# A change to a kernel

A Trainium2 kernel in raw Bass. Each change is traced through the code before it is run; then its result is given, and at the end why.

## The inputs

From the reference program:

~~~python
kernel_name = 'mk_seq_preln_d1_jaxref_r2_d8caa2'
_drawn_inputs = setup_inputs
def setup_inputs(seed: int=0):
    np.random.seed(seed)
    _w = jnp.asarray
    def _L0_attn_setup():
        import jax, jax.numpy as jnp
        import numpy as np
        EMBED_DIM = 512
        NUM_HEADS = 16
        HEAD_DIM = EMBED_DIM // NUM_HEADS
        FEATURE_EPS = 1e-06
        DEN_EPS = 1e-06
        key = jax.random.key(seed)
        k_x, k_qw, k_qb, k_ow, k_ob = jax.random.split(key, 5)
        b, l = (2, 1024)
        x = jax.random.normal(k_x, (b, l, EMBED_DIM), dtype=jnp.float32)
        s = 1.0 / np.sqrt(EMBED_DIM)
        qkv_w = jax.random.uniform(k_qw, (3 * EMBED_DIM, EMBED_DIM), minval=-s, maxval=s, dtype=jnp.float32)
        qkv_b = jax.random.uniform(k_qb, (3 * EMBED_DIM,), minval=-s, maxval=s, dtype=jnp.float32)
        out_w = jax.random.uniform(k_ow, (EMBED_DIM, EMBED_DIM), minval=-s, maxval=s, dtype=jnp.float32)
        out_b = jax.random.uniform(k_ob, (EMBED_DIM,), minval=-s, maxval=s, dtype=jnp.float32)
        return {'x': x, 'qkv_w': qkv_w, 'qkv_b': qkv_b, 'out_w': out_w, 'out_b': out_b}
    _L0_attn_in = _L0_attn_setup()
    def _L0_ffn_setup():
        import jax, jax.numpy as jnp
        import numpy as np
        EPS = 1e-05
        key = jax.random.key(seed)
        kx, kw, kb = jax.random.split(key, 3)
        B, S, K, N = (8, 4096, 512, 512)
        x = jax.random.normal(kx, (B, S, K), dtype=jnp.float32)
        W = jax.random.normal(kw, (N, K), dtype=jnp.float32) * 0.02
        weight_scale = jnp.maximum(jnp.max(jnp.abs(W), axis=1, keepdims=True) / 127.0, EPS)
        weight_int8 = jnp.clip(jnp.round(W / weight_scale), -128, 127).astype(jnp.int8)
        bias = jax.random.normal(kb, (N,), dtype=jnp.float32) * 0.01
        return {'x': x, 'weight_int8': weight_int8, 'weight_scale': weight_scale, 'bias': bias}
    _L0_ffn_in = _L0_ffn_setup()
    _d = {'L0_attn_x': _L0_attn_in['x'], 'L0_attn_qkv_w': _L0_attn_in['qkv_w'], 'L0_attn_qkv_b': _L0_attn_in['qkv_b'], 'L0_attn_out_w': _L0_attn_in['out_w'], 'L0_attn_out_b': _L0_attn_in['out_b'], 'L0_ffn_weight_int8': _L0_ffn_in['weight_int8'], 'L0_ffn_weight_scale': _L0_ffn_in['weight_scale'], 'L0_ffn_bias': _L0_ffn_in['bias']}
    _x0 = _d['L0_attn_x']
    _d['L0_attn_x'] = jax.random.normal(jax.random.fold_in(jax.random.key(seed), 1), (8, 1024, 512), dtype=_x0.dtype)
    del _x0
    return _d
def setup_inputs(seed=0):
    import zlib
    import numpy as np
    out = dict(_drawn_inputs(seed))
    spreads = {}
    factors = {'L0_attn_qkv_b': 3.677, 'L0_ffn_bias': 6.282}
    for name, (base, spread) in spreads.items():
        noise = np.random.default_rng([zlib.crc32(name.encode()), seed]).standard_normal(out[name].shape)
        drawn = base * np.exp(spread * noise) if base else spread * noise
        out[name] = jnp.asarray(drawn.astype(out[name].dtype))
    for name, factor in factors.items():
        out[name] = (out[name] * factor).astype(out[name].dtype)
    return out
~~~

## The kernel

This version passes the check below. Parts that the changes do not touch are left out, as marked.

~~~python
from contextlib import ExitStack
import numpy as np
import concourse.bass as bass
from concourse import mybir
ALU = mybir.AluOpType
ACT = mybir.ActivationFunctionType
AX = mybir.AxisListType
F32 = mybir.dt.float32
F32R = mybir.dt.float32r
BF16 = mybir.dt.bfloat16
F16 = mybir.dt.float16
I8 = mybir.dt.int8
I32 = mybir.dt.int32
P = 128
LN_EPS = 1e-05
FEATURE_EPS = 1e-06
DEN_EPS = 1e-06
SCALE_EPS = 1e-05
INT8_MAX = 127.0
SMALLEST = 1e-30
SCALE_FLOOR = 1e-20
EXPONENT_BITS = 0x7F800000
ROUND_MAGIC = 12582912.0
def build(nc, x, qkv_wt, qkv_b, qk_b, out_wt, out_b, ffn_wt, ffn_scale, ffn_bias, out):
    B, L, E = x.shape
    HEADS = 16
    D = E // HEADS
    EC = E // P
    CHUNK = P
    CB = L // CHUNK
    GROUP = 2
    GT = GROUP * CHUNK
    N = B * CB
    HG = HEADS // 4
    QK = 2 * HG
# ... lines 36 to 41 stand in the diff
    LEAD = 4 * GROUP
    LN_STEPS = 5
    WEIGHT_ORDER = (1, 0, 2)
    SCALE_STEPS = 4
    FEATURE_STEPS = 3
    VALUE_STEPS = 4
    SCALE_AT = (SCALE_STEPS, 2 * SCALE_STEPS + FEATURE_STEPS, 3 * SCALE_STEPS + FEATURE_STEPS)
    FEATURES_AT = (SCALE_STEPS + FEATURE_STEPS, 3 * SCALE_STEPS + 2 * FEATURE_STEPS)
    VALUES_AT = FEATURES_AT[1] + VALUE_STEPS
    HALF = E // P // 2
    FIRST_UNITS = (HG, HG - 1)
    BIAS_STEPS = 10
    BIAS_PARTS = (0, P // 2, 3 * P // 4)
    OUT_STEPS = 6
    X_TOP = 2.0 ** 4
    W_TOP = 2.0 ** 10
    QK_TOP = X_TOP * W_TOP
    WV_TOP = 2.0 ** 5
    V_TOP = X_TOP * WV_TOP
    V_ONE = 2.0 ** 9
    AT_TOP = 2.0 ** 14
    OUT_TOP = 2.0 ** 10
    SCORE_TOP = 2.0 ** 13
    SCORE_FACTOR = SCORE_TOP / (D * QK_TOP ** 2)
# ... lines 66 to 68 left out
    with ExitStack() as top:
        def sem(name):
            return top.enter_context(nc.semaphore(name))
        def buf(stack, name, shape, dt=F32):
            return stack.enter_context(nc.sbuf_tensor(name, shape, dt))
        ident = buf(top, "ident", [P, P])
        ident_bf = buf(top, "ident_bf", [P, P], BF16)
        ident_half = buf(top, "ident_half", [P, P], F16)
# ... lines 77 to 83 left out
        w_hi = buf(top, "w_hi", [P, EC, 3 * E], F16)
        w_lo = buf(top, "w_lo", [P, EC, 3 * E], F16)
# ... lines 86 to 118 left out
        xt_hi_done = sem("xt_hi_done")
        xt_lo_done = sem("xt_lo_done")
        qk_ready = sem("qk_ready")
        qk_done = sem("qk_done")
        qk_eps_done = sem("qk_eps_done")
        v_ready = sem("v_ready")
        v_done = sem("v_done")
        sc_ready = sem("sc_ready")
        sc_copied = sem("sc_copied")
        sc_low = sem("sc_low")
        masked = sem("masked")
        v_hi_done = sem("v_hi_done")
        v_lo_done = sem("v_lo_done")
        bias_squared = sem("bias_squared")
        squares_ready = [[sem(f"squares_ready{n}{h}") for h in range(2)] for n in range(3)]
        sums_ready = sem("sums_ready")
        sums_read = sem("sums_read")
        bounds_ready = sem("bounds_ready")
        power_step = sem("power_step")
        ident_half_ready = sem("ident_half_ready")
        kt_ready = sem("kt_ready")
        kn_done = sem("kn_done")
        o_ready = sem("o_ready")
# ... lines 142 to 147 stand in the diff
        own_head_ready = sem("own_head_ready")
        s_hi_done = sem("s_hi_done")
        s_lo_done = sem("s_lo_done")
        at_ready = sem("at_ready")
        at_hi_done = sem("at_hi_done")
        at_lo_done = sem("at_lo_done")
        op_ready = sem("op_ready")
        x1_ready = sem("x1_ready")
        stats2_ready = sem("stats2_ready")
        x1_read = sem("x1_read")
        batch_stats = sem("batch_stats")
        def upto(c, per=1, k=None):
            return c * per + (per if k is None else k)
        def updates_state(c):
            return 0 <= c < N and c % CB < CB - 1
        def updates(c):
            return c - c // CB
        with ExitStack() as one:
            wo_hi = buf(one, "wo_hi", [P, EC, E], F16)
            wo_lo = buf(one, "wo_lo", [P, EC, E], F16)
            qk_bias = buf(one, "qk_bias", [P, QK])
            qk_bias_scaled = buf(one, "qk_bias_scaled", [P, QK])
            v_bias = buf(one, "v_bias", [P, E])
            o_bias = buf(one, "o_bias", [P, E])
            xn = buf(one, "xn", [P, GROUP, E])
            stats = buf(one, "stats", [P, GROUP, 6])
            mv = buf(one, "mv", [P, GROUP, 2])
            ve = buf(one, "ve", [P, GROUP])
            sq = buf(one, "sq", [P, GROUP])
            r0 = buf(one, "r0", [P, GROUP])
            t0 = buf(one, "t0", [P, GROUP])
            t1 = buf(one, "t1", [P, GROUP])
            t2 = buf(one, "t2", [P, GROUP])
            rstd = buf(one, "rstd", [P, GROUP])
            xt_hi = buf(one, "xt_hi", [P, 2, EC, GT], F16)
            xt_lo = buf(one, "xt_lo", [P, 2, EC, GT], F16)
# ... lines 184 to 191 stand in the diff
            qk_hi = buf(one, "qk_hi", [P, 2, QK, GT], F16)
            qk_lo = buf(one, "qk_lo", [P, 2, QK, GT], F16)
            stack = buf(one, "stack", [P, 2, 2, HEADS, GT], F16)
            slab = stack[:, :, :, :, :].rearrange("p b a h t -> p (b a h t)")
            stage = [slab.bitcast(F32)[:, at * EC * E:(at + 1) * EC * E].rearrange("p (c n) -> p c n", c=EC) for at in (2, 1, 3)]
            spare = x1_ring[:, :, :].rearrange("p t n -> p (t n)")
            wo_stage = spare[:, 0:EC * E].rearrange("p (c n) -> p c n", c=EC)
            wo_squares = spare.bitcast(BF16)[:, 8 * E:12 * E].rearrange("p (c n) -> p c n", c=EC)
            bias_row = spare[0:1, 4 * E:7 * E]
            bias_squares = spare.bitcast(BF16)[0:1, 14 * E:17 * E]
            squares = [spare.bitcast(BF16)[:, (18 + 4 * n) * E:(22 + 4 * n) * E].rearrange("p (c n) -> p c n", c=EC) for n in range(3)]
            ffn_i8 = slab.bitcast(I32)[:, 0:E].rearrange("p (c n) -> p c n", c=EC)
            ones_bf = buf(one, "ones_bf", [P, P], BF16)
            sums = buf(one, "sums", [P, 4])
            bounds = buf(one, "bounds", [P, 4])
            largest = buf(one, "largest", [P, 3])
            powers = buf(one, "powers", [P, 3])
            inverse = buf(one, "inverse", [P, 3])
            qk_scale = buf(one, "qk_scale", [P, 2])
            w_scale = buf(one, "w_scale", [P, 3])
            wo_bound = buf(one, "wo_bound", [P, 1])
            wo_power = buf(one, "wo_power", [P, 1])
            wo_inverse = buf(one, "wo_inverse", [P, 1])
            wo_scale = buf(one, "wo_scale", [P, 1])
            out_unscale = buf(one, "out_unscale", [P, 1])
            eps_scaled = buf(one, "eps_scaled", [P, 2])
            a_scale = buf(one, "a_scale", [P, 1])
            v_scale = buf(one, "v_scale", [P, 1])
            den_eps = buf(one, "den_eps", [P, 1])
            v_bias_scaled = buf(one, "v_bias_scaled", [P, E])
            kn = buf(one, "kn", [P, 2, HG, P], F16)
            state = buf(one, "state", [P, HG, 4, VW])
            own_head = buf(one, "own_head", [P, HG, 4, VW])
            s_own = buf(one, "s_own", [P, HG, 4, VW])
            s_hi = buf(one, "s_hi", [P, 2, HG, 4, VW], F16)
            s_lo = buf(one, "s_lo", [P, 2, HG, 4, VW], F16)
# ... lines 228 to 233 stand in the diff
            recent_stats = buf(one, "recent_stats", [P, CB, 4])
            def bank(name, shape):
# ... lines 236 to 243 stand in the diff
                     ("kt", 0), ("qk", 7), ("xt", 0), ("v", 0))
            unit_bank = {u: n % 2 for n, u in enumerate(UNITS)}
            sum_banks = [o[:, 0, :], o[:, 1, :], st[:, :]]
            score_banks = [sc[:, i, :, :].rearrange("p g n -> p (g n)") for i in range(2)]
            first_banks = [unit[:, 0, :], unit[:, 1, :], score_banks[0], score_banks[1], o[:, 0, :], o[:, 1, :],
                           misc[:, :], score_banks[0]]
            second_banks = [score_banks[1], o[:, 0, :]]
            block = one.enter_context(nc.Block())
            @block.sync
            def _(sp):
                def load_x(c):
                    sp.dma_start(xs[:, c, :], x_t[c]).then_inc(x_loaded[c], 16)
                load_x(0)
                load_x(1)
                for n in WEIGHT_ORDER:
                    for h in range(2):
                        sp.dma_start(stage[n][:, HALF * h:HALF * (h + 1), :],
                                     qkv_wt[HALF * h * P:HALF * (h + 1) * P, n * E:(n + 1) * E].rearrange("(c p) n -> p c n", p=P)
                                     ).then_inc(w_loaded[n][h], 16)
                for c in range(GROUP, AHEAD):
                    load_x(c)
                sp.dma_start(v_bias[:, :], qkv_b[2 * E:3 * E].partition_broadcast(P)).then_inc(consts_loaded[1], 16)
                sp.dma_start(o_bias[:, :], out_b.partition_broadcast(P)).then_inc(consts_loaded[2], 16)
# ... lines 267 to 282 left out
                def stack_part(g, kq, n, since=1):
# ... lines 284 to 286 left out
                    units = slice(kq * HG, (kq + 1) * HG)
# ... lines 288 to 292 left out
                    for r in range(4):
                        sp.dma_start(stack[s * D:(s + 1) * D, g % 2, kq, r * HG:(r + 1) * HG, :],
                                     src[r * D:(r + 1) * D, g % 2, units, :]).then_inc(stacked[kq][g % 2], 16)
# ... lines 296 to 310 left out
                for t in range(RING):
                    if t == RING // 2:
                        sp.wait_ge(o_ready, upto(N - 1, 2))
# ... lines 314 to 317 left out
            def _(pool):
# ... lines 319 to 329 left out
                def add_bias(c, since=AHEAD):
# ... lines 331 to 333 left out
                    pool.tensor_tensor(xs[:, c % CB, :], xs[:, c % CB, :], o_bias[:, :], ALU.add).then_inc(xb_ready, 1)
                def refine_rstd(g, since=3):
# ... lines 336 to 343 left out
                    pool.tensor_scalar(t2[:, :], t1[:, :], -0.5 * X_TOP, 1.5 * X_TOP, ALU.mult, ALU.add).then_inc(ln_step, 1)
# ... lines 345 to 353 left out
                def split_values(c, since=GROUP):
# ... lines 355 to 358 left out
                    pool.tensor_tensor(v_lo[at], v1[at], v_hi[at], ALU.subtract).then_inc(v_lo_done, 1)
                def mask(c, r):
# ... lines 361 to 364 left out
                    pool.affine_select(out=am_hi[:, c % 2, r, :, :], in_=am_hi[:, c % 2, r, :, :], compare_op=ALU.is_ge, fill=0.0,
                                       base=0, pattern=[[0, HG], [1, CHUNK]], channel_multiplier=-1)
                    pool.affine_select(out=am_lo[:, c % 2, r, :, :], in_=am_lo[:, c % 2, r, :, :], compare_op=ALU.is_ge, fill=0.0,
                                       base=0, pattern=[[0, HG], [1, CHUNK]], channel_multiplier=-1).then_inc(masked, 1)
# ... lines 369 to 383 left out
                pool.affine_select(out=own_head[:, :, :, :], in_=own_head[:, :, :, :], compare_op=ALU.is_ge, fill=0.0,
                                   base=0, pattern=[[0, HG], [-D, 4], [0, VW]], channel_multiplier=1).then_inc(own_head_ready, 1)
                pool.wait_ge(own_head_ready, 2)
                pool.affine_select(out=own_head[:, :, :, :], in_=own_head[:, :, :, :], compare_op=ALU.is_ge, fill=0.0,
                                   base=D - 1, pattern=[[0, HG], [D, 4], [0, VW]], channel_multiplier=-1).then_inc(own_head_ready, 1)
# ... lines 389 to 426 left out
            def _(pe):
# ... lines 428 to 434 left out
                def transpose_x(c, since=AHEAD, dst=None):
                    if not since <= c < N:
                        return
                    if dst is None:
                        dst = take_bank("xt", c % GROUP, xt_lo_done, upto(c))
                    pe.wait_ge(xn_ready, upto(c))
                    for i in range(EC):
                        mm = pe.transpose(dst[:, i * P:(i + 1) * P], xn[:, c % GROUP, i * P:(i + 1) * P], ident[:, :])
                    mm.then_inc(xt_ready, 1)
                def project_qk(g, i, since=None, dst=None):
                    if not (since if since is not None else 2 if i < FIRST_UNITS[0] else 1) <= g < N // GROUP:
                        return
                    f = ((i + HG) % QK) * P
                    if dst is None:
                        dst = take_bank("qk", i, qk_done, g * QK + i + 1)
# ... lines 450 to 452 left out
                    for n, (k, wp, xp) in enumerate(terms):
                        if g == 0 and i % HG == 0 and n % (3 * HALF) == 0:
                            pe.wait_ge(w_lo_done, 2 * (i // HG) + k // HALF + 1)
                        mm = pe.matmul(dst[:, 0:GT], wp[:, k, f:f + P], xp[:, g % 2, k, :],
                                       start=(n == 0), stop=(n == len(terms) - 1))
                    mm.then_inc(qk_ready, 1)
                def project_v(g, j, since=1):
                    if not since <= g < N // GROUP:
                        return
                    dst = take_bank("v", j, v_done, upto(GROUP * g + j))
                    terms = [(k, wp, xp) for k in range(EC) for wp, xp in ((w_hi, xt_hi), (w_lo, xt_hi), (w_hi, xt_lo))]
                    for n, (k, wp, xp) in enumerate(terms):
                        if g == 0 and j == 0 and n % (3 * HALF) == 0:
                            pe.wait_ge(w_lo_done, 4 + k // HALF + 1)
                        mm = pe.matmul(dst, xp[:, g % 2, k, j * P:(j + 1) * P], wp[:, k, 2 * E:3 * E],
                                       start=(n == 0), stop=(n == len(terms) - 1))
                    mm.then_inc(v_ready, 1)
                def place(c):
                    return c // GROUP % 2, slice(c % GROUP * P, (c % GROUP + 1) * P)
                def transpose_keys(c):
                    if not updates_state(c):
                        return
                    par, at = place(c)
                    dst = take_bank("kt", c % GROUP, kn_done, updates(c) + 1).bitcast(F16)
# ... lines 477 to 479 left out
                    for p, part in enumerate((qk_hi, qk_lo)):
                        for g in range(HG):
                            mm = pe.transpose(dst[:, (p * HG + g) * P:(p * HG + g + 1) * P], part[:, par, g, at], ident_half[:, :])
                    mm.then_inc(kt_ready, 1)
                def scores(c, r):
                    if not 0 <= c < N:
                        return
                    par, at = place(c)
                    if r == 0 and c % GROUP == 0:
                        pe.wait_ge(stacked[0][par], (c // (2 * GROUP) + 1) * STACK_DMAS * 16)
                        pe.wait_ge(stacked[1][par], (c // (2 * GROUP) + 1) * STACK_DMAS * 16)
                    if 4 * c + r >= 2:
                        pe.wait_ge(sc_low, 4 * c + r - 1)
                    for n in range(HG):
                        h = n * HG + r
                        mm = pe.matmul(sc[:, r % 2, n, :], stack[0:3 * D, par, 0, h, at], stack[0:3 * D, par, 1, h, at],
                                       start=True, stop=True)
                    mm.then_inc(sc_ready, 1)
                def transpose_attn(c):
                    if not 0 <= c < N:
                        return
                    pe.wait_ge(attn_ready, upto(c))
                    if c > 0:
                        pe.wait_ge(x1_ready, upto(c - 1))
                    else:
                        pe.wait_ge(wo_sums_read, 1)
                    for i in range(EC):
                        mm = pe.transpose(misc[:, i * P:(i + 1) * P],
                                          attn[:, 4 * i:4 * i + 4, :].rearrange("p h d -> p (h d)"), ident[:, :])
                    mm.then_inc(at_ready, 1)
                def project_out(c):
                    if not 0 <= c < N:
                        return
                    if c == 0:
                        pe.wait_ge(wo_lo_done, 1)
                    pe.wait_ge(at_lo_done, upto(c))
                    terms = [(k, wp, xp) for k in range(EC) for wp, xp in ((wo_hi, at_hi), (wo_lo, at_hi), (wo_hi, at_lo))]
                    for n, (k, wp, xp) in enumerate(terms):
                        mm = pe.matmul(misc[:, :], xp[:, k, :], wp[:, k, :], start=(n == 0), stop=(n == len(terms) - 1))
                    mm.then_inc(op_ready, 1)
                def outputs(c, half):
                    if not 0 <= c < N:
                        return
# ... lines 523 to 529 stand in the diff
                    if c % CB > 0:
                        pe.wait_ge(s_lo_done, updates(c))
                        for i in range(2):
                            g = 2 * half + i
                            for qp, sp_ in ((qk_hi, s_hi), (qk_hi, s_lo), (qk_lo, s_hi)):
                                pe.matmul(o[:, half, i * 4 * VW:(i + 1) * 4 * VW], qp[:, par, HG + g, at],
                                          sp_[:, (c - 1) % 2, g, :, :].rearrange("p h w -> p (h w)"),
                                          start=clear, stop=False, skip_group_check=True)
# ... lines 538 to 548 stand in the diff
                        return
                    par, _at = place(c)
                    if half == 0:
                        pe.wait_ge(kn_done, updates(c) + 1)
                        pe.wait_ge(v_lo_done, upto(c))
                    if 2 * updates(c) + half > 0:
                        pe.wait_ge(s_added, 2 * updates(c) + half)
                    terms = ((0, v_hi), (0, v_lo), (1, v_hi))
# ... lines 557 to 564 stand in the diff
                def sum_squares(n):
                    dst = sum_banks[n]
                    for i in range(EC):
                        pe.wait_ge(squares_ready[n][i // HALF], 1)
                        pe.matmul(dst, ones_bf[:, :], squares[n][:, i, :], start=(i == 0), stop=False, skip_group_check=True)
                    pe.wait_ge(bias_squared, 1)
                    pe.matmul(dst, ones_bf[0:1, :], bias_squares[0:1, n * E:(n + 1) * E],
                              start=False, stop=True, skip_group_check=True).then_inc(sums_ready, 1)
                def first_unit(i):
                    if i == QK - 1:
                        pe.wait_ge(qk_done, 3)
                    project_qk(0, i, 0, None if i < 2 else first_banks[i])
                sum_squares(1)
                for c in range(GROUP):
                    transpose_x(c, 0)
                sum_squares(0)
                for i in range(3):
                    first_unit(i)
                sum_squares(2)
                for i in range(3, QK):
                    first_unit(i)
                project_v(0, 0, 0)
                pe.wait_ge(qk_done, 5)
                for c in range(GROUP, AHEAD):
# ... lines 589 to 592 left out
                for i in range(HG):
                    project_qk(1, i, 0)
                def sum_out_squares():
                    pe.wait_ge(wo_squared, 1)
                    for k in range(EC):
                        mm = pe.matmul(misc[:, :], ones_bf[:, :], wo_squares[:, k, :], start=(k == 0), stop=(k == EC - 1))
                    mm.then_inc(wo_sums_ready, 1)
# ... lines 600 to 638 left out
            def _(act):
# ... lines 640 to 646 left out
                def split_x(c, since=AHEAD, src=None):
                    if not since <= c < N:
                        return
                    if src is None:
# ... lines 651 to 655 left out
                    act.activation(xt_hi[:, c // GROUP % 2, :, c % GROUP * P:(c % GROUP + 1) * P],
                                   src.rearrange("p (c n) -> p c n", c=EC), ACT.Copy).then_inc(xt_hi_done, 1)
                def features(g, i, since=None, src=None):
                    if not (since if since is not None else 2 if i < FIRST_UNITS[1] else 1) <= g < N // GROUP:
                        return
                    f = (i + HG) % QK
# ... lines 662 to 664 left out
                    if src is None:
                        src = unit[:, unit_bank[("qk", i)], :]
                    act.activation(relu[:, i % 4, :], src[:, 0:GT], ACT.Relu, bias=qk_bias_scaled[:, f:f + 1]).then_inc(qk_done, 1)
                def split_qk(g, p, since=1):
# ... lines 669 to 676 left out
                    if g > 1:
                        act.wait_ge(o_ready, upto(GROUP * g - 3, 2))
# ... lines 679 to 682 left out
                def split_values(c, since=GROUP):
# ... lines 684 to 686 left out
                    if c >= AHEAD:
                        act.wait_ge(o_ready, upto(c - AHEAD, 2))
                        act.wait_ge(st_ready, 2 * updates(c - AHEAD + 1))
                    act.wait_ge(v_done, upto(c))
                    act.activation(v_hi[at], v1[at], ACT.Copy).then_inc(v_hi_done, 1)
                def copy_scores(c, r):
                    if not 0 <= c < N:
                        return
                    if r == 0 and c >= 2:
                        act.wait_ge(o_ready, upto(c - 2, 2))
                    act.wait_ge(sc_ready, upto(c, 4, r + 1))
                    act.activation(am_hi[:, c % 2, r, :, :], sc[:, r % 2, :, :], ACT.Copy, scale=SCORE_FACTOR).then_inc(sc_copied, 1)
                def copy_keys(c):
                    if not updates_state(c):
                        return
                    if updates(c) > 0:
                        act.wait_ge(st_ready, 2 * updates(c))
                    act.wait_ge(kt_ready, updates(c) + 1)
                    act.activation(kn[:, :, :, :], unit[:, unit_bank[("kt", c % GROUP)], :].bitcast(F16).rearrange(
                        "p (a g n) -> p a g n", a=2, g=HG), ACT.Copy).then_inc(kn_done, 1)
                def split_state(c):
                    if not updates_state(c):
                        return
                    if c > 0:
# ... lines 711 to 716 stand in the diff
                    act.wait_ge(at_ready, upto(c))
                    act.activation(at_hi[:, :, :], misc[:, :].rearrange("p (c n) -> p c n", c=EC), ACT.Copy).then_inc(at_hi_done, 1)
                def bound_out():
                    act.wait_ge(wo_sums_read, 1)
                    act.activation(wo_bound[:, :], sums[:, 3:4], ACT.Sqrt, scale=1.01).then_inc(wo_bound_ready, 1)
                def high_out():
                    act.wait_ge(out_step, OUT_STEPS)
                    act.activation(wo_hi[:, :, :], wo_stage, ACT.Copy, scale=wo_scale[:, 0:1]).then_inc(wo_hi_done, 1)
                def square_half(n, h):
                    act.wait_ge(w_loaded[n][h], 16)
                    own = slice(HALF * h, HALF * (h + 1))
                    act.activation(squares[n][:, own, :], stage[n][:, own, :], ACT.Square).then_inc(squares_ready[n][h], 1)
                def bound(n):
                    act.wait_ge(sums_read, WEIGHT_ORDER.index(n) + 1)
                    act.activation(bounds[:, n:n + 1], sums[:, n:n + 1], ACT.Sqrt, scale=2.0 * E * 1.01).then_inc(bounds_ready, 1)
                def high_half(n, h):
                    own = slice(HALF * h, HALF * (h + 1))
                    act.wait_ge(power_step, SCALE_AT[WEIGHT_ORDER.index(n)])
                    act.activation(w_hi[:, own, n * E:(n + 1) * E], stage[n][:, own, :], ACT.Copy,
                                   scale=w_scale[:, n:n + 1]).then_inc(w_hi_done, 1)
                act.wait_ge(consts_loaded[3], 16)
                act.activation(bias_squares, bias_row, ACT.Square).then_inc(bias_squared, 1)
                ln_root(0, 0)
# ... lines 740 to 750 left out
                act.activation(ident_half[:, :], ident[:, :], ACT.Copy).then_inc(ident_half_ready, 1)
                act.activation(ident_bf[:, :], ident[:, :], ACT.Copy).then_inc(ffn_w_ready, 1)
# ... lines 753 to 765 left out
                ln_root(1, 0)
                act.wait_ge(power_step, FEATURES_AT[1])
                features(0, 4, 0, first_banks[4])
                features(0, 5, 0, first_banks[5])
                split_qk(0, 2, 0)
                for c in range(GROUP, AHEAD):
                    split_x(c, 0, second_banks[c - GROUP])
                features(0, 6, 0, first_banks[6])
                features(0, 7, 0, first_banks[7])
                split_qk(0, 3, 0)
                act.wait_ge(qk_hi_done, PAIRS)
                act.wait_ge(w_lo_done, 2)
                for s, part in STACK_PARTS[1][0:2]:
                    for r in range(4):
                        act.dma_start(stack[s * D:(s + 1) * D, 0, 1, r * HG:(r + 1) * HG, :],
                                      qk_hi[r * D:(r + 1) * D, 0, HG:QK, :]).then_inc(stacked[1][0], 16)
                    features(1, s // 2, 0)
                    if s == 0:
                        ln_root(2, 0)
                for c in range(GROUP):
                    split_values(c, 0)
                features(1, 2, 0)
                for n in range(-LEAD, N + LEAD, GROUP):
                    g = n // GROUP
# ... lines 790 to 795 stand in the diff
                    features(g + 1, 1)
                    split_values(n)
                    split_values(n + 1)
                    features(g + 1, 2)
                    copy_scores(n, 0)
                    copy_scores(n, 1)
                    split_attn(n - 2)
                    split_qk(g + 1, 0)
                    features(g + 1, 3)
                    copy_scores(n, 2)
                    features(g + 1, 4)
                    split_qk(g + 1, 1)
                    features(g + 1, 5)
                    features(g + 1, 6)
                    ln_root(g + 2)
                    copy_scores(n, 3)
# ... lines 812 to 817 stand in the diff
                        bound_out()
                    split_qk(g + 1, 3)
                    copy_scores(n + 1, 0)
                    copy_scores(n + 1, 1)
                    split_attn(n - 1)
                    if n == 0:
                        high_out()
                act.wait_ge(sc_ready, upto(N - 3, 4))
                act.dma_start(ffn_i8, ffn_wt.rearrange("(c p) n -> p c n", p=P)).then_inc(consts_loaded[6], 16)
                act.wait_ge(consts_loaded[6], 16)
                act.activation(ffn_w[:, :, :], ffn_i8.bitcast(I8), ACT.Copy).then_inc(ffn_w_ready, 1)
            @block.vector
            def _(dve):
                def ln_moments(g, since=3):
                    if not since <= g < N // GROUP:
                        return
                    for c in (GROUP * g, GROUP * g + 1):
                        dve.wait_ge(x_loaded[c % CB], (c // CB + 1) * 16)
                        dve.bn_stats(stats[:, c % GROUP, :], xs[:, c % CB, :]).then_inc(ln_stats, 1)
                    for c in (GROUP * g, GROUP * g + 1):
                        dve.wait_ge(ln_stats, upto(c))
                        dve.nop(nofuse=True)
                        dve.bn_aggr(mv[:, c % GROUP, :], stats[:, c % GROUP, :]).then_inc(ln_mv, 1)
                    dve.wait_ge(ln_mv, upto(GROUP * g + 1))
                    dve.tensor_scalar(ve[:, :], mv[:, :, 1], LN_EPS, None, ALU.add).then_inc(ln_var, 1)
# ... lines 843 to 854 left out
                def split_x(c, since=AHEAD, src=None):
                    if not since <= c < N:
                        return
                    if src is None:
                        src = unit[:, unit_bank[("xt", c % GROUP)], :]
                    par, at = c // GROUP % 2, slice(c % GROUP * P, (c % GROUP + 1) * P)
                    dve.wait_ge(xt_hi_done, upto(c))
                    dve.tensor_tensor(xt_lo[:, par, :, at], src.rearrange("p (c n) -> p c n", c=EC),
                                      xt_hi[:, par, :, at], ALU.subtract).then_inc(xt_lo_done, 1)
                def finish_values(g, j, since=1):
# ... lines 865 to 869 left out
                    dve.tensor_tensor(v1[:, g % 2, j, :, 0:D],
                                      unit[:, unit_bank[("v", j)], :].rearrange("p (h d) -> p h d", h=HEADS),
                                      v_bias_scaled[:, :].rearrange("p (h d) -> p h d", h=HEADS), ALU.add).then_inc(v_done, 1)
                def split_scores(c, r):
# ... lines 874 to 876 left out
                    dve.scalar_tensor_tensor(out=am_lo[:, c % 2, r, :, :], in0=sc[:, r % 2, :, :], scalar=SCORE_FACTOR,
                                             in1=am_hi[:, c % 2, r, :, :], op0=ALU.mult, op1=ALU.subtract).then_inc(sc_low, 1)
# ... lines 879 to 882 left out
                    dve.tensor_tensor(at_lo[:, :, :], misc[:, :].rearrange("p (c n) -> p c n", c=EC),
                                      at_hi[:, :, :], ALU.subtract).then_inc(at_lo_done, 1)
                def residual(c):
                    if not 0 <= c < N:
                        return
                    dve.wait_ge(xb_ready, upto(c))
                    dve.wait_ge(op_ready, upto(c))
                    dve.scalar_tensor_tensor(out=xs[:, c % CB, :], in0=misc[:, :], scalar=out_unscale[:, 0:1], in1=xs[:, c % CB, :],
                                             op0=ALU.mult, op1=ALU.add).then_inc(x1_ready, 1)
                def x1_moments(c):
                    if not 0 <= c < N:
                        return
                    p = c % CB
                    dve.wait_ge(x1_ready, upto(c))
                    if c >= 2:
                        dve.wait_ge(x1_read, upto(c - 2))
                    dve.bn_stats(stats2[:, c % 2, :], xs[:, p, :]).then_inc(stats2_ready, 1)
                    dve.wait_ge(stats2_ready, upto(c))
                    dve.tensor_reduce(recent_stats[:, p, 2:3], xs[:, p, :], AX.X, ALU.max)
                    dve.bn_aggr(recent_stats[:, p, 0:2], stats2[:, c % 2, :])
                    dve.tensor_reduce(recent_stats[:, p, 3:4], xs[:, p, :], AX.X, ALU.min).then_inc(x1_read, 1)
                    if p == CB - 1:
                        dve.wait_ge(x1_read, upto(c))
                        dve.tensor_copy(all_stats[:, c // CB], recent_stats[:, :, :]).then_inc(batch_stats, 1)
                def normalise(c):
                    if not 0 <= c < N:
                        return
                    dve.wait_ge(o_ready, upto(c, 2))
                    dve.tensor_scalar(den[:, :, :], o[:, :, 0:HB * VW].rearrange("p a (h w) -> p a h w", w=VW)[:, :, :, D],
# ... lines 912 to 923 stand in the diff
                    dve.wait_ge(st_ready, 2 * updates(c) + half + 1)
                    if updates(c) > 0:
                        dve.wait_ge(s_masked, updates(c))
                    own = state[:, 2 * half:2 * half + 2, :, :].rearrange("p g h w -> p (g h w)")
                    new = st[:, 0:8 * VW]
                    if c % CB == 0:
                        ins = dve.tensor_scalar(own, new, SCORE_FACTOR, None, ALU.mult)
                    else:
                        ins = dve.scalar_tensor_tensor(out=own, in0=new, scalar=SCORE_FACTOR, in1=own, op0=ALU.mult, op1=ALU.add)
                    ins.then_inc(s_added, 1)
                n = [0]
                def step(ins):
                    n[0] += 1
                    ins.then_inc(power_step, 1)
                    dve.wait_ge(power_step, n[0])
                def square_half(k, h):
                    dve.wait_ge(w_loaded[k][h], 16)
                    own = slice(HALF * h, HALF * (h + 1))
                    dve.tensor_tensor(squares[k][:, own, :], stage[k][:, own, :], stage[k][:, own, :], ALU.mult).then_inc(squares_ready[k][h], 1)
                def largest_sum(k):
                    dve.wait_ge(sums_ready, WEIGHT_ORDER.index(k) + 1)
                    dve.tensor_reduce(sums[:, k:k + 1], sum_banks[k], AX.X, ALU.max).then_inc(sums_read, 1)
                def scale_weights(k):
                    dve.wait_ge(bounds_ready, WEIGHT_ORDER.index(k) + 1)
                    own = slice(k, k + 1)
                    if k < 2:
                        step(dve.tensor_scalar(largest[:, own], bounds[:, own], FEATURE_EPS, None, ALU.add))
# ... lines 951 to 956 left out
                def scale_features(k):
                    at = slice(k * HG, (k + 1) * HG)
# ... lines 959 to 963 left out
                def scale_values():
                    step(dve.tensor_scalar(v_scale[:, :], inverse[:, 2:3], V_TOP, None, ALU.mult))
                    step(dve.tensor_scalar(a_scale[:, :], inverse[:, 0:1], inverse[:, 1:2], SCORE_TOP / D, ALU.mult, ALU.mult))
# ... lines 967 to 1035 left out
                def weight_inverse(half):
                    if half == 0:
# ... lines 1038 to 1040 left out
                        bias_of(dve.tensor_tensor(w_safe[:, :], w_safe[:, :], is_zero, ALU.add))
                    bias_of(dve.reciprocal(w_inverse[:, halves[half]], w_safe[:, halves[half]]))
                    if half == 1:
# ... lines 1044 to 1093 left out
        with ExitStack() as two:
            ROUNDS = N // RING
            DEEP = 4
# ... lines 1097 to 1127 left out
            tp = [two.enter_context(nc.psum_tensor(f"tp{i}", [P, 2 * EC, P], BF16)) for i in range(DEEP)]
# ... lines 1129 to 1174 left out
            def _(pool):
                def add_residual(i, t, first, last):
# ... lines 1177 to 1180 left out
                    pool.tensor_tensor(res[:, t % RING, :], y[:, t % DEEP, :], tile_x1(t, last), ALU.add).then_inc(res_ready, 1)
# ... lines 1182 to 1186 left out
            def _(pe):
                def transpose(i, t, first):
# ... lines 1189 to 1191 left out
                    for k in range(EC):
                        mm = pe.transpose(tp[t % DEEP][:, k, :], xq[:, t % DEEP, k * P:(k + 1) * P], ident_bf[:, :])
                    mm.then_inc(tp_ready, 1)
# ... lines 1195 to 1205 left out
                pe.transpose(acc[0][:, 0:P], row_max[:, 0:1].to_broadcast([P, P]), ident[:, :]).then_inc(rows_turned, 1)
# ... lines 1207 to 1217 left out
            def _(act):
# ... lines 1219 to 1221 left out
                def fetch(i, first):
# ... lines 1223 to 1226 left out
                    act.activation(cur[:, :, :], src, ACT.Copy).then_inc(cur_ready, 1)
# ... lines 1228 to 1235 left out
                def turn_out(i, t, first):
# ... lines 1237 to 1239 left out
                    act.activation(xq_t[:, t % DEEP, :, :], tp[t % DEEP][:, 0:EC, :], ACT.Copy).then_inc(xq_t_ready, 1)
# ... lines 1241 to 1251 left out
            def _(dve):
# ... lines 1253 to 1261 left out
                step(dve.tensor_scalar(ve_all[:, :], col(1), LN_EPS, None, ALU.add))
# ... lines 1263 to 1273 left out
                step(dve.tensor_scalar(t2_all[:, :], t1_all[:, :], -0.5, 1.5, ALU.mult, ALU.add))
# ... lines 1275 to 1305 left out
                select(dve.tensor_reduce(inv_sum[:, :], inv_own[:, :], AX.X, ALU.add))
                select(dve.tensor_scalar(one_row[:, :], ident[:, :], 0.0, inv_sum[:, 0:1], ALU.mult, ALU.add))
                assert m[0] == SELECT_STEPS
                dve.tensor_scalar(dq[:, :], w_safe[:, :], x_scale[:, 0:1], None, ALU.mult).then_inc(dq_ready, 1)
                def quantise(i, t, first):
# ... lines 1311 to 1313 left out
                    dve.tensor_scalar(xq[:, t % DEEP, :], u[:, t % DEEP, :], ROUND_MAGIC, ROUND_MAGIC, ALU.add, ALU.subtract
# ... lines 1315 to 1330 left out
def kernel(L0_attn_x, L0_attn_qkv_w, L0_attn_qkv_b, L0_attn_out_w, L0_attn_out_b, L0_ffn_weight_int8,
# ... lines 1332 to 1335 left out
    E = L0_attn_x.shape[-1]
# ... lines 1337 to 1353 left out
~~~

## The check

Each version is built for the chip and then run in the instruction-level simulator with its race detector on. The run must end, and the outputs must be finite and agree with the reference within bounds. A version can fail by a data race, a semaphore race, a deadlock, NaN or inf, wrong values, a read of memory that it has not written, or a refusal by the build. The simulator fills memory that was never written with NaN and refuses most reads of bytes that still belong to an earlier tile. The race detector takes semaphore waits and drains, with what follows from them, as order. Queue order serves between TensorE's matmuls and transposes, except in the row-tile case below; on another engine it does not order a compute instruction's write after an earlier compute instruction's read, whatever the distance. It also counts as data races, when nothing orders them, two engines on one PSUM bank and 32-partition quadrant, reads included; two matmuls from different row tiles of one tiling mode into one bank and quadrant; and two Pool instructions in which different Q7 cores both read or both write the same 16 partitions, the cores being counted from each operand's start partition. A wait on an engine's compute instruction covers its earlier compute instructions. Most reads of SBUF or PSUM bytes last written under another tensor's name are refused, padding included.

## Change 1, to the kernel above

~~~diff
--- before.py
+++ after.py
@@ -36,6 +36,7 @@
     PAIRS = QK // 2
     VW = D + 1
     HB = HEADS // 2
+    APART = HB - 1
     AHEAD = 2 * GROUP
     STACK_DMAS = 3 * 4
     STACK_PARTS = (((0, "hi"), (1, "hi"), (2, "lo")), ((0, "hi"), (2, "hi"), (1, "lo")))
@@ -142,6 +143,8 @@
         den_ready = sem("den_ready")
         rden_ready = sem("rden_ready")
         attn_ready = sem("attn_ready")
+        low_copied = sem("low_copied")
+        num_ready = sem("num_ready")
         st_ready = sem("st_ready")
         s_added = sem("s_added")
         s_masked = sem("s_masked")
@@ -184,8 +187,8 @@
             relu = buf(one, "relu", [P, 4, GT])
             f_t = buf(one, "f_t", [P, QK, GT])
             v1 = buf(one, "v1", [P, 2, GROUP, HEADS, VW])
-            v_hi = buf(one, "v_hi", [P, 2, GROUP, HEADS, VW], F16)
-            v_lo = buf(one, "v_lo", [P, 2, GROUP, HEADS, VW], F16)
+            v_halves = buf(one, "v_halves", [P, 2, GROUP, HEADS, 2, VW], F16)
+            v_hi, v_lo = v_halves[:, :, :, :, 0, :], v_halves[:, :, :, :, 1, :]
             halves_of = x1_ring[:, RING // 2:RING, :].rearrange("p t n -> p (t n)").bitcast(F16).rearrange(
                 "p (a b r g t) -> p a b r g t", a=2, b=2, r=4, g=HG)
             am_hi, am_lo = halves_of[:, 0], halves_of[:, 1]
@@ -228,6 +231,7 @@
             den = buf(one, "den", [P, 2, HB])
             rden = buf(one, "rden", [P, 2, HB])
             attn = buf(one, "attn", [P, HEADS, D])
+            num = buf(one, "num", [P, 2, HB, D])
             at_hi = buf(one, "at_hi", [P, EC, P], F16)
             at_lo = buf(one, "at_lo", [P, EC, P], F16)
             stats2 = buf(one, "stats2", [P, 2, 6])
@@ -236,8 +240,10 @@
                 return one.enter_context(nc.psum_tensor(name, shape, F32))
             unit = bank("unit", [P, 2, 512])
             sc = bank("sc", [P, 2, HG, CHUNK])
-            o = bank("o", [P, 2, 512])
-            st = bank("st", [P, 512])
+            o_st = bank("o_st", [P, 3, 512])
+            o, st = o_st[:, 0:2, :], o_st[:, 2, :]
+            o_flat = o_st[:, :, :].rearrange("p a n -> p (a n)")
+            o_parts = [o_flat[:, a * 512:a * 512 + 2 * HB * VW].rearrange("p (s h w) -> p s h w", s=2, w=VW) for a in range(2)]
             misc = bank("misc", [P, 512])
             UNITS = (("v", 1), ("xt", 1), ("kt", 1), ("qk", 0), ("qk", 1),
                      ("qk", 2), ("qk", 3), ("qk", 4), ("qk", 5), ("qk", 6),
@@ -523,7 +529,7 @@
                     par, at = place(c)
                     if half == 0:
                         if c > 0:
-                            pe.wait_ge(attn_ready, upto(c - 1))
+                            pe.wait_ge(num_ready, upto(c - 1))
                         pe.wait_ge(v_lo_done, upto(c))
                     pe.wait_ge(masked, upto(c, 4, 2 * half + 2))
                     clear = True
@@ -538,11 +544,16 @@
                                 clear = False
                     for n in range(HB):
                         h = half * HB + n
-                        for am, vp in ((am_hi, v_hi), (am_hi, v_lo), (am_lo, v_hi)):
-                            mm = pe.matmul(o[:, half, n * VW:(n + 1) * VW], am[:, c % 2, h // HG, h % HG, :],
-                                           vp[:, par, c % GROUP, h, :], start=clear,
-                                           stop=(n == HB - 1 and am is am_lo), skip_group_check=True)
-                            clear = False
+                        high, low = am_hi[:, c % 2, h // HG, h % HG, :], am_lo[:, c % 2, h // HG, h % HG, :]
+                        dst = o[:, half, n * VW:(n + 1) * VW]
+                        if n < APART:
+                            pe.matmul(o_parts[half][:, :, n, :], high, v_halves[:, par, c % GROUP, h, :, :],
+                                      start=clear, stop=False, skip_group_check=True)
+                        else:
+                            pe.matmul(dst, high, v_hi[:, par, c % GROUP, h, :], start=False, stop=False, skip_group_check=True)
+                            pe.matmul(dst, high, v_lo[:, par, c % GROUP, h, :], start=False, stop=False, skip_group_check=True)
+                        mm = pe.matmul(dst, low, v_hi[:, par, c % GROUP, h, :], start=False, stop=(n == HB - 1), skip_group_check=True)
+                        clear = False
                     mm.then_inc(o_ready, 1)
                 def keys_values(c, half):
                     if not updates_state(c):
@@ -557,8 +568,8 @@
                     for i in range(2):
                         g = 2 * half + i
                         for n, (kp, vp) in enumerate(terms):
-                            mm = pe.matmul(st[:, i * 4 * VW:(i + 1) * 4 * VW], kn[:, kp, g, :],
-                                           vp[:, par, c % GROUP, 4 * g:4 * g + 4, :].rearrange("p h w -> p (h w)"),
+                            mm = pe.matmul(st[:, i * 4 * VW:(i + 1) * 4 * VW].rearrange("p (h w) -> p h w", w=VW), kn[:, kp, g, :],
+                                           vp[:, par, c % GROUP, 4 * g:4 * g + 4, :],
                                            start=(i == 0 and n == 0), stop=(i == 1 and n == len(terms) - 1), skip_group_check=True)
                     mm.then_inc(st_ready, 1)
                 pe.wait_ge(pool_consts, 4)
@@ -711,6 +722,14 @@
                         act.wait_ge(o_ready, upto(c - 1, 2))
                     act.wait_ge(s_masked, updates(c) + 1)
                     act.activation(s_hi[:, c % 2], s_own[:, :, :, :], ACT.Copy).then_inc(s_hi_done, 1)
+                def copy_low(c):
+                    if not 0 <= c < N:
+                        return
+                    if c > 0:
+                        act.wait_ge(attn_ready, upto(c - 1))
+                    act.wait_ge(o_ready, upto(c, 2))
+                    act.activation(num[:, :, :, :], o[:, :, APART * VW:(APART + HB) * VW].rearrange("p a (h w) -> p a h w", w=VW)[:, :, :, 0:D],
+                                   ACT.Copy).then_inc(low_copied, 1)
                 def split_attn(c):
                     if not 0 <= c < N:
                         return
@@ -790,6 +809,7 @@
                     copy_scores(n - 1, 2)
                     split_x(n + 3)
                     copy_scores(n - 1, 3)
+                    copy_low(n - 2)
                     copy_keys(n - 1)
                     split_state(n - 2)
                     features(g + 1, 0)
@@ -812,6 +832,7 @@
                     copy_keys(n)
                     split_state(n - 1)
                     split_qk(g + 1, 2)
+                    copy_low(n - 1)
                     features(g + 1, 7)
                     split_x(n + 4)
                     if n == 0:
@@ -912,12 +933,18 @@
                                       den_eps[:, 0:1], 1.0 / AT_TOP, ALU.max, ALU.mult).then_inc(den_ready, 1)
                     dve.wait_ge(den_ready, upto(c))
                     dve.reciprocal(rden[:, :, :], den[:, :, :]).then_inc(rden_ready, 1)
+                    dve.wait_ge(low_copied, upto(c))
+                    dve.tensor_tensor(num[:, :, 1:HB, :], o[:, :, 0:APART * VW].rearrange("p a (h w) -> p a h w", w=VW)[:, :, :, 0:D],
+                                      num[:, :, 1:HB, :], ALU.add).then_inc(num_ready, 1)
                     if c > 0:
                         dve.wait_ge(at_ready, upto(c - 1))
                     dve.wait_ge(rden_ready, upto(c))
-                    dve.tensor_tensor(attn[:, :, :].rearrange("p (a h) d -> p a h d", a=2),
-                                      o[:, :, 0:HB * VW].rearrange("p a (h w) -> p a h w", w=VW)[:, :, :, 0:D],
-                                      rden[:, :, :].unsqueeze(3).to_broadcast([P, 2, HB, D]), ALU.mult).then_inc(attn_ready, 1)
+                    rows = attn[:, :, :].rearrange("p (a h) d -> p a h d", a=2)
+                    dve.tensor_tensor(rows[:, :, APART:HB, :], num[:, :, 0:1, :],
+                                      rden[:, :, APART:HB].unsqueeze(3).to_broadcast([P, 2, 1, D]), ALU.mult)
+                    dve.wait_ge(num_ready, upto(c))
+                    dve.tensor_tensor(rows[:, :, 0:APART, :], num[:, :, 1:HB, :],
+                                      rden[:, :, 0:APART].unsqueeze(3).to_broadcast([P, 2, APART, D]), ALU.mult).then_inc(attn_ready, 1)
                 def add_to_state(c, half):
                     if not updates_state(c):
                         return
~~~

### Trace

1. The diff, hunk by hunk.
 - `APART = HB - 1`: constant, 7, since HB = 16 // 2 = 8.
 - Semaphores `low_copied` and `num_ready` are new.
 - `v_hi`, `v_lo` become views of one F16 buffer `v_halves` [P, 2, 2, 16, 2, 33].
 - `num` [P, 2, 8, 32] F32 is new in SBUF.
 - `o` and `st` become views of one PSUM tensor `o_st` [P, 3, 512], with `o_flat` and `o_parts`.
 - `outputs`: the wait on `attn_ready` becomes `num_ready`; high·v_hi and high·v_lo become one matmul for n < 7.
 - `keys_values`: the operands keep a 3-D shape.
 - ACT gains `copy_low(c)`, called as `copy_low(n - 2)` and `copy_low(n - 1)`.
 - `normalise`: adds `num`, splits the `attn` product in two.

2. Are the PSUM sizes and indices legal? Banks: unit 2, sc 2, o_st 3, misc 1, total 8, as before. `o_parts[a]` covers words 512a to 512a+528, viewed as s=2, h=8, w=33. For n=6 the second piece is 264+198 = 462 to 495, inside the 512-word bank. For n=7 it would be 495 to 528 and cross, which is why n=7 takes the else branch. Output [P,2,33] and moving operand `v_halves[:, par, c % GROUP, h, :, :]` [P,2,33] agree, 66 columns. The output is F32, as the Trainium skill requires of a matmul on trn2.

3. Do the written-bits behave? For c % CB == 0, n=0 has start=True, clears the bank's bits and writes slots 0 and 8. Later matmuls find clear bits and overwrite, then the `low` matmul adds. For c % CB > 0 the first state matmul has start=True over slots 0 to 3 and clears the whole bank, so low slots 8 to 14 are overwritten on first touch. At n=7 `clear` is already False on both paths, so start=False is right. The PSUM page's rule about first_mm on only the first group in a bank is met.

4. Are the values put together correctly? `copy_low` reads words 231 to 495, slots 7 to 14: `num[:, :, 0]` is head 7 in full, `num[:, :, 1:8]` the low parts of heads 0 to 6. DVE then adds slots 0 to 6. `rows[APART:HB]` takes `num` 0 and `rows[0:APART]` takes `num` 1 to 7. `den` reads column 32 of slots 0 to 7; the low share of heads 0 to 6 is not in it, and it would be the residue of the ones column, set in an omitted line (V_ONE = 2^9 is exact in F16). The arithmetic holds.

5. Are the `v_halves` bytes written before use, under one name? ACT writes the `v_hi` view and Pool the `v_lo` view with `v_lo_done`; `outputs` waits `v_lo_done` upto(c), and `keys_values` likewise. Offsets are multiples of 2 bytes. `keys_values` has 4×33 on both sides. This closes.

6. Is `num` protected across chunks? `copy_low(c)` waits `attn_ready` upto(c-1), carried by the last DVE read of `num`; the un-incremented product ahead of it is covered by the same wait. DVE waits `low_copied` before the add and `num_ready` before the second product. Both hazards close. The growth is 2 KiB of SBUF.

7. May PE overwrite `o` after `num_ready` upto(c-1)? DVE's reads of `o` are `den` and the add, both at or before that increment, and `copy_low` precedes it through `low_copied`. The new products read `num` and `rden` only. So PE against the readers is ordered.

8. What about the two readers against each other? ACT:
 `act.wait_ge(o_ready, upto(c, 2))`
 `act.activation(num..., o[:, :, APART * VW:(APART + HB) * VW]...)`
DVE:
 `dve.wait_ge(o_ready, upto(c, 2))`
 `dve.tensor_scalar(den[:, :, :], o[:, :, 0:HB * VW]...).then_inc(den_ready, 1)`
For c=0 both wait for o_ready = 2; for c=20, 42; for c=63, 128. The two instructions touch the same two banks of `o_st` on all four quadrants, and `copy_low` has no wait on `den_ready` or `rden_ready`. The Trainium skill's PSUM page says ScalarE-read with VectorE-read on one bank and quadrant collides, even at disjoint columns.

9. Could other lines order den(c) before copy_low(c)? Within `normalise(c)`, DVE stops at `dve.wait_ge(low_copied, upto(c))` just after `den` and `rden`. Any later DVE instruction therefore comes after `copy_low(c)`; an ACT wait on one before `copy_low(c)` would deadlock. Only `den_ready` or `rden_ready` could carry the order; no printed ACT line up to `copy_low` waits on either. The other wait there, `attn_ready` upto(c-1), concerns the previous chunk.

10. Could `copy_low(c)` be ordered before den(c)? That needs DVE to have waited, ahead of `normalise(c)`, on something issued after `copy_low(c)`, such as sc_copied of `copy_scores(n, 0)`. `normalise` itself waits only on `o_ready` before `den`. The DVE main loop is among the omitted lines, so an accidental order of that kind is not excluded. `split_attn(n - 2)`, two `copy_scores` later, needs the finished `attn`, which leaves a short window for it.

11. The new add reads `o` on DVE after `low_copied`, so it does not meet ACT. The deadlock question depends on the same omitted DVE order: ACT reaches `copy_low(n - 2)` after `copy_scores(n - 1, 3)`, which needs sc_low of (n-1, 1); DVE must place that split before `normalise(n - 2)`. The printed lines show no cycle.

12. Weighing: indices, accumulation and buffer reuse hold. The unordered pair is ACT's `copy_low` and DVE's `den` read, released by the same `o_ready` value onto the same banks, from the first chunk on. A data race by PSUM bank conflict is the forecast; a deadlock from the hidden loop order is the lesser possibility.

Verdict before the run: it fails with a data race (chance of passing: 13 in 100).

### Result

The version failed with a data race.

~~~text
PsumBankConflict: PSUM bank conflict (core 0): Activation READ(o_st) and the earlier DVE READ(o_st) both use PSUM bank 4, partitions 0-31, and nothing orders them: the earlier instruction is DVE instruction #85 and engine Activation is only synchronized with DVE instructions through #79.
Prior Instruction I-19114 : DVE TensorScalarPtr wait:S[o_ready]>=2 out=[dt.float32@den_set:[[16, 128], [1, 16]]] in=[dt.float32@o_st_set+32:[[1536, 128], [512, 2], [33, 8]], dt.float32@den_eps_set:[[1, 128], [1, 1]], 0.00006103515625] op0=AluOpType.max reverse0=False op1=AluOpType.mult reverse1=False apply_transpose=False is_tensor_scalar_addr=False is_scalar_tensor_tensor=False is_tensor_tensor_scan=False negate_second_output=False  update:S[den_ready]++1
Current Instruction I-15832 : ACT Activation wait:S[o_ready]>=2 out=[dt.float32@num_set:[[512, 128], [1, 512]]] in=[dt.float32@o_st_set+231:[[1536, 128], [512, 2], [33, 8], [1, 32]], 0, 1, 0] func=ActivationFunctionType.Copy  update:S[low_copied]++1
~~~

## Trying a fix

Step 8 found it: ACT's `copy_low` read, offset 231, meets DVE's `den` read, offset 32, both released by `o_ready` >= 2 on PSUM bank 4. `den` is DVE #85; ACT is synchronized only through #79. Waiting for `low_copied` before `den` supplies the order without any new ACT wait.

~~~diff
--- before.py
+++ after.py
@@ -930,9 +930,9 @@
                         return
                     dve.wait_ge(o_ready, upto(c, 2))
+                    dve.wait_ge(low_copied, upto(c))
                     dve.tensor_scalar(den[:, :, :], o[:, :, 0:HB * VW].rearrange("p a (h w) -> p a h w", w=VW)[:, :, :, D],
                                       den_eps[:, 0:1], 1.0 / AT_TOP, ALU.max, ALU.mult).then_inc(den_ready, 1)
                     dve.wait_ge(den_ready, upto(c))
                     dve.reciprocal(rden[:, :, :], den[:, :, :]).then_inc(rden_ready, 1)
-                    dve.wait_ge(low_copied, upto(c))
                     dve.tensor_tensor(num[:, :, 1:HB, :], o[:, :, 0:APART * VW].rearrange("p a (h w) -> p a h w", w=VW)[:, :, :, 0:D],
                                       num[:, :, 1:HB, :], ALU.add).then_inc(num_ready, 1)
~~~

Both DVE reads of `o` now follow `copy_low(c)`. Because `copy_low(c)` waits for `attn_ready` of chunk c-1, the earlier products also finish before `rden` is rewritten, as the wait on `den_ready` before the reciprocal already ensured. DVE already waited for `low_copied` two instructions later, and no printed ACT line needs `den` or `rden` earlier, so a new deadlock is unlikely. An existing cycle or another fault in left-out lines remains the main risk. Chance of passing: 84 in 100.

The patched version passed the check.

The run confirms that the moved wait passes the check; the patched version was not run on a chip. It cures the fault: the two readers of `o` now take turns, and the new sum stays as the change wanted it. It gives up the overlap of `den` and its reciprocal with `copy_low`. That the earlier products finish before `rden` is rewritten follows from the printed waits, but no run tested it alone.

## Why change 1 failed

The check counts two engines' reads of one PSUM bank and quadrant as a conflict, and the skill's PSUM page counts ScalarE-read with VectorE-read, at disjoint columns too. In the original kernel `normalise` made both reads of `o` on DVE, with no `copy_low` beside it. On a chip (not run) the same page says overlapping reads raise `PSUM_COLLISION` and mostly return wrong data.

The trace in hindsight. Step 8 decided it by setting the two `o_ready` waits side by side, and step 9 correctly left only `den_ready` or `rden_ready` as possible carriers of the order from `den` to `copy_low`.

Steps 10 and 11 rested on the left-out DVE loop, and step 4 on a left-out line for the ones column; each said so. The message settles step 10's doubt, since "nothing orders them". Step 11's deadlock doubt is answered for the patched version, which waits on `low_copied` even earlier and still ends. Its pass also bears out the arithmetic of steps 3 and 4 within the check's bounds.

Step 12's words that buffer reuse holds are right for `rden` too. In change 1 the waits in `normalise` put the products of chunk c-1, which read `rden`, before the reciprocal of chunk c, which rewrites it: DVE issues `den` of chunk c after those products and waits for `den_ready` upto(c) before the reciprocal, and a wait on an engine's compute instruction covers its earlier compute instructions.

To carry over. When a change gives a second engine an access to a PSUM bank and 32-partition quadrant that another engine already uses, look for a wait, or a chain of waits, that orders the two, because one shared producer semaphore starts both and orders neither, and disjoint columns do not help.
